# A change to a kernel

A Trainium2 kernel in raw Bass. Each change is traced through the code before it is run; then its result is given, and at the end why.

## The inputs

From the reference program:

~~~python
kernel_name = 'mk_adaln_attn_ffn_d1_seqx_r8_ba4d8b'
~~~

The reference program's inputs, by name, type and shape:

~~~text
x: float32 [8, 128, 512]
itok_B_0_23: int32 [8]
itok_B_4_50: int32 [8]
L0_cond_W: float32 [512, 512]
L0_cond_b: float32 [512]
L0_cond_lora_As: float32 [32, 512, 16]
L0_cond_lora_Bs: float32 [32, 16, 512]
L0_attn_scales_q: float32 [4, 4096]
L0_attn_scales_k: float32 [4, 1024]
L0_attn_scales_v: float32 [4, 1024]
L0_attn_scales_o: float32 [32, 512]
L0_attn_qw_q: int32 [512, 4096]
L0_attn_qw_k: int32 [512, 1024]
L0_attn_qw_v: int32 [512, 1024]
L0_attn_qw_o: int32 [4096, 512]
L0_cond2_A: float32 [64, 512, 16]
L0_cond2_B: float32 [64, 16, 512]
L0_ffn_gamma: float32 [512]
L0_ffn_beta: float32 [512]
L0_ffn_w1: float32 [512, 512]
L0_ffn_b1: float32 [512]
L0_ffn_w3: float32 [512, 512]
L0_ffn_b3: float32 [512]
~~~

## The kernel

This version passes the check below. Parts that the changes do not touch are left out, as marked.

~~~python
import concourse.bass as bass
from concourse import mybir
from contextlib import ExitStack
import numpy as np
# ... lines 5 to 10 stand in the diff
AX = mybir.AxisListType
P = 128
B = 8
D = 512
T = B * P
C = D // P
NH, NKV = 32, 8
REP = NH // NKV
R = 16
HALF = T // 2
HB = B // 2
ZERO = 8.0
# ... lines 23 to 28 stand in the diff
K_ID, K_COS, K_SIN, K_TRI, K_ONE, K_BLK = 0, P, 2 * P, 3 * P, 4 * P, 5 * P
K_MAG, K_PAR, K_END = K_BLK + B, K_BLK + B + 1, K_BLK + B + 3
def shape_constants():
    t = np.zeros((P, K_END), np.float32)
    t[:, K_ID:K_ID + P] = np.eye(P, dtype=np.float32)
    inv = (np.float32(1.0) / np.power(np.float32(10000.0), np.arange(0, P, 2, dtype=np.float32) / np.float32(P)))
    ang = (np.arange(P, dtype=np.float32)[None, :] * inv.astype(np.float32)[:, None]).astype(np.float32)
    t[:, K_COS:K_COS + P] = np.concatenate([np.cos(ang), np.cos(ang)], 0)
    t[:, K_SIN:K_SIN + P] = np.concatenate([-np.sin(ang), np.sin(ang)], 0)
# ... lines 38 to 44 stand in the diff
          low_a, low_b, gamma, beta, w1, b1, w3, b3, out):
    const_dram = nc.inline_tensor(shape_constants(), name="shape_constants").ap()
    ctx = ExitStack()
    with ctx:
        ctx.enter_context(nc.allow_non_contiguous_dma(reason="a bias of 512 values, one per partition"))
        def sb(name, shape, dt=F32):
            return ctx.enter_context(nc.sbuf_tensor(name, shape, dt))
        def sem(name):
            return ctx.enter_context(nc.semaphore(name))
        consts = sb("consts", [P, K_END])
        ident, ones = consts[:, K_ID:K_ID + P], consts[:, K_ONE:K_ONE + P]
        cos, sin = consts[:, K_COS:K_COS + P], consts[:, K_SIN:K_SIN + P]
        low_mask = consts[:, K_BLK:K_BLK + B]
# ... lines 58 to 63 stand in the diff
        h_hi = sb("h_hi", [P, C, T], F32R)
        h_lo = sb("h_lo", [P, C, T], F32R)
        ctx_hi = sb("ctx_hi", [P, 2, T], F32R)
        ctx_lo = sb("ctx_lo", [P, 2, T], F32R)
        wkv_i = sb("wkv_i", [P, 2, C, P], I32)
        wkv = sb("wkv", [P, 2, C, P], F32R)
        wq_i = sb("wq_i", [P, C, REP * P], I32)
        wq = sb("wq", [P, 2, C, P], F32R)
        wo_i = sb("wo_i", [P, 2, D], I32)
        wo = sb("wo", [P, 2, D], F32R)
        stage = sb("stage", [P, 4, HALF])
# ... lines 75 to 84 left out
        probs = sb("probs", [P, 2, 2, HALF])
# ... lines 86 to 98 left out
        rows = sb("rows", [P, 3, D])
        w_q = sb("w_q", [P, 4, D], BF16)
        y_qT = sb("y_qT", [P, 2, 2, C, P], BF16)
# ... lines 102 to 104 left out
        low_gT = sb("low_gT", [P, D])
# ... lines 106 to 114 left out
        nA = qT[:, 1, 0:C * P].rearrange("p (c n) -> p c n", c=C)
        nB = qT[:, 1, C * P:C * P + D]
        uT = kT[:, :]
        w_nat = [probs[:, i, j, :] for i in range(2) for j in range(2)] + [swap_q[:, 0, :], swap_q[:, 1, :], swap_k[:, 0, :], swap_k[:, 1, :]]
        w_rounded = [w_q[:, k, :] for k in range(4)] + [y_qT[:, m, k, :, :].rearrange("p c n -> p (c n)") for m in range(2) for k in range(2)]
        diag = probsT[:, :, :]
        sc_nat = rope_c[:, 0, :]
        so_nat = rope_c[0:NH, 1, :]
        low_h = kT[:, 0:2 * P]
        q_flat = qT[:, :, :].rearrange("p a (b i) -> p (a b) i", i=D)
# ... lines 125 to 131 stand in the diff
        var = sb("var", [P, B])
        std = sb("std", [P, B])
        rstd = sb("rstd", [P, 3, B])
        y_max = sb("y_max", [P, 2, B])
        y_scale = sb("y_scale", [P, 2, B])
        y_inv = sb("y_inv", [P, 2, B])
        pair = [ctx.enter_context(nc.psum_tensor(f"pair{n}", [P, 2, HALF], F32)) for n in range(3)]
        flow = [ctx.enter_context(nc.psum_tensor(f"flow{n}", [P, HALF], F32)) for n in range(2)]
        banks = [pair[n // 2][:, n % 2, :] for n in range(6)] + [flow[0][:, :], flow[1][:, :]]
        d_const, d_la, d_na, d_bias = sem("d_const"), sem("d_la"), sem("d_na"), sem("d_bias")
# ... lines 142 to 148 left out
        d_out = [sem("d_out0"), sem("d_out1")]
# ... lines 150 to 168 left out
        scores_done, negmax_done = sem("scores_done"), sem("negmax_done")
        exp_done, inv_done, probs_done = sem("exp_done"), sem("inv_done"), sem("probs_done")
        probsT_done, probsT_kept = sem("probsT_done"), sem("probsT_kept")
        pv_done, ctx_kept, ctx_split = sem("pv_done"), sem("ctx_kept"), sem("ctx_split")
        so_set, mask_made, table_set = sem("so_set"), sem("mask_made"), sem("table_set")
        lowh_done, lowh_kept, low_done = sem("lowh_done"), sem("lowh_kept"), sem("low_done")
        low_summed, low_mean, low_centred, low_scaled = sem("low_summed"), sem("low_mean"), sem("low_centred"), sem("low_scaled")
        squares_done = sem("squares_done")
        var_done, std_done, ln_done = sem("var_done"), sem("std_done"), sem("ln_done")
        scaled_done, b3_added = sem("scaled_done"), sem("b3_added")
# ... lines 179 to 191 stand in the diff
                  [(Q, 0), (O, 1), (Q, 1), (Q, 2), (Q, 3), (K, 2), (O, 2), (O, 3), (K, 3), (O, 0)],
                  [(Q, 0), (O, 1), (Q, 1), (Q, 2), (Q, 3), (V, 0), (V, 1), (O, 2), (O, 3), (V, 2), (O, 0)],
                  [(Q, 0), (O, 1), (Q, 1), (Q, 2), (Q, 3), (V, 3), (O, 2), (O, 3), (O, 0)]]
        STEPS = [(h, s) for h in range(REP) for s in PERIOD[h]]
        SKIPPED = 3
        def present(h, s, first, last):
            if first and h == 0 and s[0] == O and s[1] > 0:
                return False
            return not (last and (s[0] in (K, V) or s[0] == Q and h >= 2))
        def by_act(s):
# ... lines 202 to 229 left out
            if first:
                return None
            return [(t[0] - REP, t[1]) for t in STEPS if pair_of(*t) == pair_of(h, s, last)][-1]
        STEPS_LOOP = steps_by(NKV - 1, REP - 1, (O, 0), False, True)
        DRAINS_LOOP = drains_by(NKV - 1, REP - 1, (O, 0), False, True)
        Q_PAIRS = [pair[0], pair[1], pair[2], pair[0]]
        V_PAIRS = [pair[1], pair[2], pair[0], pair[1]]
        TAIL_PAIR = {1: 0, 2: 2, 3: 1}
        STRIP = 2 * R
        STRIPS = [slice(STRIP * q, STRIP * q + STRIP) for q in range(HB)]
# ... lines 240 to 251 stand in the diff
            body(0, True, False)
            with eng.Fori(1, NKV - 1) as g:
                body(g, False, False)
            body(NKV - 1, False, True)
        def wait(eng, s, n):
            if not isinstance(n, int) or n > 0:
                eng.wait_ge(s, n)
        half = [slice(0, HALF), slice(HALF, T)]
        def linear_bank(k):
            return banks[k]
# ... lines 262 to 269 left out
        def seq(b):
            return slice(b * P, (b + 1) * P)
# ... lines 272 to 277 left out
        def _(sp):
# ... lines 279 to 324 left out
            for m, row in enumerate((gamma, beta, b1)):
                sp.dma_start(rows[:, m, :], row.partition_broadcast(P)).then_inc(d_rows, 16)
# ... lines 327 to 352 left out
            for b in range(B):
                if b < LATE_OUT:
                    sp.wait_ge(out_made, b + 1)
                else:
                    sp.wait_ge(out_late, b - LATE_OUT + 1)
                sp.dma_start(out[b, :, :], y_out[:, b % 2, :]).then_inc(d_out[b % 2], 16)
            for s in d_out:
                sp.wait_ge(s, 16 * (B // 2))
        @block.gpsimd
        def _(pool):
            for c in range(C):
                pool.dma_start(W_nat[c], W[seq(c), :]).then_inc(d_w[c], 16)
# ... lines 365 to 369 left out
            pool.dma_start(bias_col[:, :], bias.rearrange("(c p) -> p c", p=P)).then_inc(d_bias, 16)
# ... lines 371 to 377 left out
            def early_part(table, source, into, f, done):
                pool.tensor_tensor(per_seq(into[:, f, :]), per_seq(source), on_each_seq(table), ALU.mult).then_inc(done, 1)
            def early_add(count, f, target, parts, done):
                pool.wait_ge(early_cos, count)
                pool.wait_ge(early_sin, count)
                pool.tensor_tensor(target[:, half[f]], parts[0][:, f, :], parts[1][:, f, :], ALU.add).then_inc(done, 1)
# ... lines 384 to 398 left out
            def body(g, first, last):
                for h in range(REP):
                    n = REP * g + h
                    ahead = not (last and h == 3)
                    def q_part(table, source, into, ready, done, f):
                        pool.wait_ge(*ready)
                        wait(pool, q_roped, 2 * n + f + 1)
                        pool.tensor_tensor(per_seq(into[:, f, :]), per_seq(source[:, f, :]), on_each_seq(table), ALU.mult).then_inc(done, 1)
# ... lines 407 to 411 left out
                    def q_add(f):
                        pool.wait_ge(q_cos, 2 * n + f + 1)
                        pool.wait_ge(q_sin, 2 * n + f + 1)
                        pool.tensor_tensor(qT[:, (h + 1) % 2, half[f]], rope_c[:, f, :], rope_s[:, f, :], ALU.add).then_inc(q_roped, 1)
                    def k_cosine(f):
                        pool.wait_ge(swapped_k, 32 * g + 32)
                        pool.tensor_tensor(per_seq(raw_k[:, f, :]), per_seq(raw_k[:, f, :]), on_each_seq(cos), ALU.mult).then_inc(k_cos, 1)
                    def k_sine(f):
                        pool.wait_ge(swapped_k, 32 * g + 32)
                        pool.tensor_tensor(per_seq(swap_k[:, f, :]), per_seq(swap_k[:, f, :]), on_each_seq(sin), ALU.mult).then_inc(k_sin, 1)
                    def k_add(f):
# ... lines 423 to 425 left out
                        pool.tensor_tensor(kT[:, half[f]], raw_k[:, f, :], swap_k[:, f, :], ALU.add).then_inc(k_roped, 1)
                    def normalise(f):
                        pool.wait_ge(inv_done, 2 * n + f + 1)
                        pr = per_seq(probs[:, 0, f, :])
                        pool.tensor_tensor(pr, pr, rowinv[:, f, :].unsqueeze(2).broadcast_to([P, HB, P]), ALU.mult).then_inc(probs_done, 1)
# ... lines 431 to 452 left out
                            k_add(1)
                    if ahead:
                        if not (first and h == 0):
                            pool.wait_ge(dve_drained, drains_by(g, h, (O, 3), first, last))
                        pool.tensor_copy(so_now[:, (h + 1) % 2:(h + 1) % 2 + 1, :], so_cols[:, bass.ds(n + 1, 1), :]).then_inc(so_set, 1)
                    if not (last and h >= 1):
                        copy_scale((h + 1) % 2, n + 3, q_scale_set)
                    if h == 0 and not last:
                        copy_scale(3, NH + NKV + 1 + g, v_scale_set)
            over_groups(pool, body)
# ... lines 463 to 480 stand in the diff
            def load_x(f):
                for b in range(HB * f, HB * f + HB):
                    act.dma_start(x_nat[b], x[b, :, :]).then_inc(d_x[b], 16)
            load_x(0)
            act.dma_start(consts[:, P:K_END], const_dram[:, P:K_END]).then_inc(d_tables, 16)
            load_x(1)
            def load_ff(k):
                act.dma_start(w_nat[k], (w1, w3)[k // C][seq(k % C), :]).then_inc(d_ff[k], 16)
            for k in range(C):
                load_ff(k)
            act.wait_ge(d_const, 16)
            act.activation(std[:, 0:1], ident[:, 0:1], ACT.Exp).then_inc(table_set, 1)
            def keep_x(b, bank):
                act.wait_ge(xT_done, b + 1)
                act.activation(accT[:, :, seq(b)], bank.rearrange("p (c n) -> p c n", c=C), ACT.Copy).then_inc(xT_act, 1)
            for c in range(0, C, 2):
                keep_x(c, banks[c])
                act.wait_ge(WT_done, c + 1)
                act.activation(WT[:, :, seq(c)], banks[4 + c].rearrange("p (c n) -> p c n", c=C), ACT.Copy).then_inc(WT_act, 1)
            def keep_weights(k):
                m, oc = k // C, k % C
                act.wait_ge(ffT_done, k // 2 + 1)
                act.activation(ffT[:, m, :, oc * P:(oc + 2) * P].rearrange("p c (k n) -> p c k n", k=2),
                               banks[7 - k // 2 % 2].bitcast(BF16).rearrange("p (k c n) -> p c k n", k=2, c=C),
                               ACT.Copy).then_inc(ffT_kept, 1)
            def keep_upper(k):
                f, c = k // C, k % C
                act.wait_ge(lin_done, k + 1)
                act.activation(h_hi[:, c, half[f]], linear_bank(k), ACT.Identity, bias=bias_col[:, c:c + 1]).then_inc(hi_made, 1)
# ... lines 510 to 520 left out
            def dequant(dst, src, made):
                act.activation(dst, src, ACT.Copy, bias=-ZERO).then_inc(made, 1)
# ... lines 523 to 529 left out
            def early(kind, u, f, n=0):
                act.wait_ge(early_proj, 4 * u + 1)
                act.activation(early_home(kind, f), banks[0], ACT.Copy,
                               scale=sc_now[:, scale_slot(kind, n), 0:1]).then_inc(early_first, 1)
            def early_wide(kind, u, into, n=0):
                act.wait_ge(early_proj, 4 * u + 1)
                act.activation(flat(raw(kind)[:, :, :]), flat(into[:, :, :]), ACT.Copy,
                               scale=sc_now[:, scale_slot(kind, n), 0:1]).then_inc(early_first, 1)
            def exps(n, f, bank):
                act.wait_ge(negmax_done, 2 * n + f + 1)
                for b in range(HB):
                    e = act.activation(probs[:, 0, f, seq(b)], bank[:, seq(b)], ACT.Exp,
                                       bias=negmax[:, f, b:b + 1], accum_out=rowsum[:, f, b:b + 1])
# ... lines 543 to 554 left out
            for m in range(2):
                act.wait_ge(ffrow_done, m + 1)
                act.activation(ff_row[:, m, :], banks[4 + m], ACT.Copy).then_inc(ffrow_kept, 1)
# ... lines 558 to 562 left out
            act.activation(low_bT[:, :, :], banks[7].rearrange("p (c n) -> p c n", c=C), ACT.Copy).then_inc(lowT_kept, 1)
            act.wait_ge(lowT_done, 2)
            act.activation(low_aT[:, :], banks[4], ACT.Copy).then_inc(lowT_kept, 1)
# ... lines 566 to 571 left out
            for f in range(2):
                act.wait_ge(vT_done, f + 1)
                act.activation(v_now[:, HB * f:HB * f + HB, :], per_seq(banks[4 + f]), ACT.Copy).then_inc(v_kept, 1)
            def body(g, first, last):
                for h in range(REP):
                    n = REP * g + h
                    def drain_first(kind, n):
                        act.wait_ge(step_done, steps_by(g, h, (kind, 0), first, last))
                        act.activation(flat(raw(kind)[:, :, :]), flat(pair[pair_of(h, (kind, 0), last)][:, :, :]), ACT.Copy,
                                       scale=sc_now[:, scale_slot(kind, h), 0:1]).then_inc(act_drained, 1)
                    def keep_turned(f):
                        act.wait_ge(probsT_done, 2 * n + f + 1)
                        act.activation(probsT[:, f, :], flow[f][:, :], ACT.Copy).then_inc(probsT_kept, 1)
                    def keep_values(turned, f):
                        act.wait_ge(vT_done, 2 * turned + f + 1)
                        act.activation(v_now[:, HB * f:HB * f + HB, :], per_seq(flow[f][:, :]), ACT.Copy).then_inc(v_kept, 1)
                    def keep_upper_context(f):
                        act.wait_ge(pv_done, 2 * n + f + 1)
                        act.activation(ctx_hi[:, h % 2, half[f]], flow[f][:, :], ACT.Copy).then_inc(ctx_kept, 1)
# ... lines 591 to 626 left out
            act.activation(low_sum[:, 1:2], low_sum[:, 0:1], ACT.Copy, scale=-1.0 / D).then_inc(low_mean, 1)
            act.wait_ge(low_mean, 1)
            act.activation(low_aT[:, :], low_aT[:, :], ACT.Identity, bias=low_sum[:, 1:2]).then_inc(low_centred, 1)
            act.activation(std[:, 0:1], ident[:, 0:1], ACT.Sqrt).then_inc(table_set, 1)
            act.wait_ge(d_rows, 64)
            for c in range(C):
                act.wait_ge(lowh_done, HB * (c + 1))
                act.activation(accT[:, c, :], accT[:, c, :], ACT.Identity, bias=b3_col[:, c:c + 1]).then_inc(b3_added, 1)
            for k in range(HB, B):
                act.wait_ge(low_done, k + 1)
                act.activation((rope_c, rope_s)[k % 2][:, k // 2 % 2, :], banks[LOW_ORDER[k]], ACT.Square, accum_out=squares[:, k - HB:k - HB + 1]).then_inc(squares_done, 1)
            act.wait_ge(var_done, 1)
            act.activation(std[:, :], var[:, :], ACT.Sqrt).then_inc(std_done, 1)
# ... lines 640 to 689 stand in the diff
            def link(ins):
                own[0] += 1
                ins.then_inc(dve_own, 1)
                dve.wait_ge(dve_own, own[0])
            dve.wait_ge(d_const, 16)
            dve.tensor_copy(ident_b[:, :], ident).then_inc(consts_made, 1)
            def quantise_weights(k):
                m, c = k // C, k % C
                src, scale, inv = w_nat[k], ff_scale[:, m, c:c + 1], ff_inv[:, m, c:c + 1]
                dve.wait_ge(d_ff[k], 16)
                link(dve.tensor_reduce(inv, src, AX.X, ALU.max, apply_absolute_value=True))
                link(dve.tensor_scalar(scale, inv, 1.0 / QMAX, TINY, ALU.mult, ALU.max))
                link(dve.reciprocal(inv, scale))
                link(dve.tensor_scalar(src, src, inv, MAGIC, ALU.mult, ALU.add))
                link(dve.tensor_scalar(src, src, MAGIC + QMAX, MAGIC - QMAX, ALU.min, ALU.max))
                dve.tensor_scalar(w_rounded[k], src, MAGIC, None, ALU.subtract).then_inc(ffq_made, 1)
                dve.tensor_scalar(diag[:, m, seq(c)], ident, scale, None, ALU.mult).then_inc(diag_made, 1)
            def keep_x(b, bank):
                dve.wait_ge(xT_done, b + 1)
                dve.tensor_copy(accT[:, :, seq(b)], bank.rearrange("p (c n) -> p c n", c=C)).then_inc(xT_dve, 1)
            for c in range(1, C, 2):
                keep_x(c, banks[c])
                dve.wait_ge(WT_done, c + 1)
                dve.tensor_copy(WT[:, :, seq(c)], banks[4 + c].rearrange("p (c n) -> p c n", c=C)).then_inc(WT_dve, 1)
            def keep_scales():
                dve.wait_ge(scT_done, 1)
                dve.tensor_scalar(sc_cols[:, 0:NH, :], banks[6][:, 0:P].rearrange("p (g h) -> p h g", g=C), SCALE, None, ALU.mult).then_inc(scT_kept, 1)
# ... lines 717 to 722 left out
            def keep_lora_rows(f):
                dve.wait_ge(u_done, f + 1)
                dve.tensor_tensor(per_seq(uT[:, half[f]]), per_seq(banks[4 + f]),
                                  lora_mask[:, HB * f:HB * f + HB].unsqueeze(2).broadcast_to([P, HB, P]),
                                  ALU.mult).then_inc(u_kept, 1)
            def keep_rest(k):
                f, c = k // C, k % C
                dve.wait_ge(hi_made, k + 1)
                dve.scalar_tensor_tensor(out=h_lo[:, c, half[f]], in0=linear_bank(k), scalar=bias_col[:, c:c + 1],
                                         in1=h_hi[:, c, half[f]], op0=ALU.add, op1=ALU.subtract).then_inc(lo_made, 1)
            dve.wait_ge(d_tables, 16)
            dve.tensor_scalar(lora_mask[:, :], low_mask, 2.0, None, ALU.mult).then_inc(mask_made, 1)
# ... lines 735 to 751 left out
            def early_groups(kind, u, f, n=0):
                into = early_home(kind, f)
                dve.wait_ge(early_first, u + 1)
                for j in range(1, C):
# ... lines 756 to 758 left out
                    dve.scalar_tensor_tensor(out=into, in0=banks[j], scalar=sc_now[:, scale_slot(kind, n), j:j + 1], in1=into,
                                             op0=ALU.mult, op1=ALU.add).then_inc(early_added, 1)
            def early_wide(kind, u, pairs, n=0):
                into = flat(raw(kind)[:, :, :])
                dve.wait_ge(early_first, u + 1)
                for j in range(1, C):
# ... lines 765 to 767 left out
                    dve.scalar_tensor_tensor(out=into, in0=flat(pairs[j][:, :, :]), scalar=sc_now[:, scale_slot(kind, n), j:j + 1],
                                             in1=into, op0=ALU.mult, op1=ALU.add).then_inc(early_added, 1)
            def maxima(n, f, last_head=False):
                dve.wait_ge(scores_done, 2 * n + f + 1)
                dve.tensor_reduce(negmax[:, f, :], per_seq(score_bank(f, last_head)), AX.X, ALU.max, negate=True).then_inc(negmax_done, 1)
# ... lines 773 to 785 left out
            def body(g, first, last):
                for h in range(REP):
# ... lines 788 to 791 left out
                    def drain(kind, j):
# ... lines 793 to 801 left out
                        dve.scalar_tensor_tensor(out=into, in0=flat(pair[pair_of(h, (kind, j), last)][:, :, :]),
                                                 scalar=sc_now[:, scale_slot(kind, h), j:j + 1], in1=into,
                                                 op0=ALU.mult, op1=ALU.add).then_inc(dve_drained, 1)
                    def add_output(c):
# ... lines 806 to 812 left out
                        a = accT[:, c, :]
                        dve.scalar_tensor_tensor(out=a, in0=flat(pair[pair_of(h, (O, c), last)][:, :, :]),
                                                 scalar=so_now[:, (h if c == 0 else h - 1) % 2, c:c + 1],
                                                 in1=a, op0=ALU.mult, op1=ALU.add).then_inc(dve_drained, 1)
# ... lines 817 to 843 left out
                    if last and h == 0:
                        dve.tensor_reduce(low_sum[:, 0:1], low_aT[:, :], AX.X, ALU.add).then_inc(low_summed, 1)
# ... lines 846 to 855 left out
            for i, c in enumerate(range(1, C)):
                dve.wait_ge(step_done, STEPS_LOOP + i + 1)
                dve.wait_ge(dve_drained, drains_by(NKV - 1, REP - 1, (O, c), False, True))
                a = accT[:, c, :]
                dve.scalar_tensor_tensor(out=a, in0=flat(pair[TAIL_PAIR[c]][:, :, :]), scalar=so_now[:, (NH - 1) % 2, c:c + 1],
                                         in1=a, op0=ALU.mult, op1=ALU.add).then_inc(dve_drained, 1)
            dve.wait_ge(lowh_done, HB * C)
            dve.tensor_tensor(low_h.rearrange("p (j n) -> p j n", j=2), flow[0][:, 0:2 * P].rearrange("p (j n) -> p j n", j=2),
                              parity.unsqueeze(2).broadcast_to([P, 2, P]), ALU.mult).then_inc(lowh_kept, 1)
            evens = [LOW_ORDER[k] for k in range(HB)]
            for k, b in enumerate(evens):
                dve.wait_ge(low_done, k + 1)
# ... lines 868 to 873 stand in the diff
                    link(ins)
            by_parity = var[:, :].rearrange("p (q j) -> p j q", j=2)
            dve.tensor_scalar(by_parity[:, 0, :], moments[:, :, 1].rearrange("p (q j) -> p j q", j=2)[:, 0, :], EPS, None, ALU.add)
            dve.wait_ge(squares_done, HB)
            link(dve.tensor_scalar(by_parity[:, 1, :], squares[:, :], 1.0 / D, EPS, ALU.mult, ALU.add))
            dve.tensor_scalar(rstd[:, 2, :], var[:, :], 0.5, None, ALU.mult).then_inc(var_done, 1)
            dve.wait_ge(std_done, 1)
            link(dve.reciprocal(rstd[:, 0, :], std[:, :]))
            link(dve.tensor_tensor(rstd[:, 1, :], rstd[:, 0, :], rstd[:, 0, :], ALU.mult))
            link(dve.tensor_tensor(rstd[:, 1, :], rstd[:, 1, :], rstd[:, 2, :], ALU.mult))
# ... lines 884 to 937 stand in the diff
            def turn_x(b, bank):
                pe.wait_ge(d_x[b], 16)
                for c in range(C):
                    mm = pe.transpose(bank[:, seq(c)], x_nat[b][:, seq(c)], ident)
                mm.then_inc(xT_done, 1)
            def lora_rows(f):
                for c in range(C):
                    mm = pe.matmul(banks[4 + f], lA[:, c, :], accT[:, c, half[f]], start=(c == 0), stop=(c == C - 1))
                mm.then_inc(u_done, 1)
            for o in range(C):
                turn_x(o, banks[o])
                pe.wait_ge(d_w[o], 16)
                for c in range(C):
                    mm = pe.transpose(banks[4 + o][:, seq(c)], W_nat[o][:, seq(c)], ident)
                mm.then_inc(WT_done, 1)
            def turn_scales():
                pe.wait_ge(xT_act, 4)
                pe.wait_ge(d_sc, 64)
                pe.transpose(banks[6][:, 0:P], sc_nat[:, 0:P], ident)
                for j in range(2):
                    a = P + C * NKV * j
                    pe.transpose(banks[6][:, a:a + C * NKV], sc_nat[0:C * NKV, (1 + j) * P:(2 + j) * P],
                                 ident[0:C * NKV, 0:C * NKV])
                for c in range(C):
                    a = P + 2 * C * NKV + NH * c
                    mm = pe.transpose(banks[6][:, a:a + NH], so_nat[:, seq(c)], ident[0:NH, 0:NH])
                mm.then_inc(scT_done, 1)
            def turn_weights(k):
# ... lines 966 to 969 left out
                for i in range(2):
                    for c in range(C):
                        mm = pe.transpose(bank[:, (i * C + c) * P:(i * C + c + 1) * P], w_rounded[k + i][:, seq(c)], ident_b[:, :])
                mm.then_inc(ffT_done, 1)
            def linear(k):
                f, o = k // C, k % C
                for c in range(C):
                    pe.matmul(linear_bank(k), WT[:, c, seq(o)], accT[:, c, half[f]], start=(c == 0), stop=False)
            def linear_lora(k):
                f, o = k // C, k % C
                pe.wait_ge(u_kept, f + 1)
                pe.matmul(linear_bank(k), lB[:, seq(o)], uT[:, half[f]], start=False, stop=True).then_inc(lin_done, 1)
# ... lines 982 to 1014 left out
            def scores(f, par, bank):
                pe.matmul(bank, ident_b[:, :], on_each_seq(tri_b[:, :]), start=True, stop=False)
                for b in range(HB):
                    t = seq(HB * f + b)
                    mm = pe.matmul(bank[:, seq(b)], qT[:, par, t], kT[:, t], start=False, stop=(b == HB - 1))
                mm.then_inc(scores_done, 1)
            def turn_values(f, bank):
                for b in range(HB):
                    mm = pe.transpose(bank[:, seq(b)], raw_v[:, f, seq(b)], ident)
                mm.then_inc(vT_done, 1)
            def double_step(into, w, upper, lower):
                for f in range(2):
                    pe.matmul(into[:, f, :], w, upper[:, half[f]], start=True, stop=False)
                    mm = pe.matmul(into[:, f, :], w, lower[:, half[f]], start=False, stop=True)
                mm.then_inc(step_done, 1)
            def early_wide(kind, j, into):
                w = wkv[:, 1, j, :] if kind == V else wq[:, 1, j, :]
                for f in range(2):
                    pe.matmul(into[:, f, :], w, h_hi[:, j, half[f]], start=True, stop=False)
                    mm = pe.matmul(into[:, f, :], w, h_lo[:, j, half[f]], start=False, stop=True)
                mm.then_inc(early_proj, 1)
# ... lines 1036 to 1060 left out
            for c in range(C):
                mm = pe.transpose(banks[7][:, seq(c)], nB[:, seq(c)], ident)
            mm.then_inc(lowT_done, 1)
            pe.wait_ge(ffrow_kept, 2)
            for c in range(C):
                mm = pe.transpose(banks[4][:, seq(c)], nA[:, c, :], ident)
            mm.then_inc(lowT_done, 1)
# ... lines 1068 to 1089 left out
            def body(g, first, last):
                for h in range(REP):
# ... lines 1092 to 1110 left out
                    def output(c):
# ... lines 1112 to 1118 left out
                        double_step(pair[pair_of(h, (O, c), last)], wo[:, slot, seq(c)], ctx_hi[:, slot, :], ctx_lo[:, slot, :])
                    def turn_probs(f):
# ... lines 1121 to 1123 left out
                        for b in range(HB):
                            mm = pe.transpose(flow[f][:, seq(b)], probs[:, 0, f, seq(b)], ident)
                        mm.then_inc(probsT_done, 1)
                    def context(f):
# ... lines 1128 to 1130 left out
                        for b in range(HB):
                            mm = pe.matmul(flow[f][:, seq(b)], v_now[:, HB * f + b, :], probsT[:, f, seq(b)],
                                           start=(b == 0), stop=(b == HB - 1), skip_group_check=True)
                        mm.then_inc(pv_done, 1)
# ... lines 1135 to 1198 left out
            for c in range(1, C):
# ... lines 1200 to 1202 left out
                double_step(pair[TAIL_PAIR[c]], wo[:, slot, seq(c)], ctx_hi[:, slot, :], ctx_lo[:, slot, :])
            for c in range(C):
                pe.wait_ge(dve_drained, DRAINS_LOOP + c)
                for q in range(HB):
                    mm = pe.matmul(flow[0][STRIPS[q], 0:2 * P], low_bT[:, c, STRIPS[q]], accT[:, c, two_seqs(q)],
                                   start=(c == 0), stop=(c == C - 1), skip_group_check=True)
                    mm.then_inc(lowh_done, 1)
            pe.wait_ge(lowh_kept, 1)
            pe.wait_ge(low_centred, 1)
            for b in LOW_ORDER:
                pe.matmul(banks[b], low_h[STRIPS[b // 2], seq(b % 2)], low_aT[STRIPS[b // 2], :],
                          start=True, stop=True).then_inc(low_done, 1)
# ... lines 1215 to 1267 stand in the diff
        'L0_ffn_beta', 'L0_ffn_w1', 'L0_ffn_b1', 'L0_ffn_w3', 'L0_ffn_b3']
def kernel(**inputs):
    import concourse.bacc as bacc
    from concourse.bass_utils import run_bass_kernel_spmd
    nc = bacc.Bacc("TRN2", target_bir_lowering=False, num_devices=1)
    arrays, args = {}, []
    for name in _INS:
        a = np.ascontiguousarray(inputs[name])
        arrays[f"in_{name}"] = a
        args.append(nc.dram_tensor(f"in_{name}", a.shape, mybir.dt.from_np(a.dtype), kind="ExternalInput").ap())
# ... lines 1278 to 1281 left out
~~~

## The check

Each version is built for the chip and then run in the instruction-level simulator with its race detector on. The run must end, and the outputs must be finite and agree with the reference within bounds. A version can fail by a data race, a semaphore race, a deadlock, NaN or inf, wrong values, a read of memory that it has not written, or a refusal by the build. The simulator fills memory that was never written with NaN and refuses most reads of bytes that still belong to an earlier tile. The race detector takes semaphore waits and drains, with what follows from them, as order. Queue order serves between TensorE's matmuls and transposes, except in the row-tile case below; on another engine it does not order a compute instruction's write after an earlier compute instruction's read, whatever the distance. It also counts as data races, when nothing orders them, two engines on one PSUM bank and 32-partition quadrant, reads included; two matmuls from different row tiles of one tiling mode into one bank and quadrant; and two Pool instructions in which different Q7 cores both read or both write the same 16 partitions, the cores being counted from each operand's start partition. A wait on an engine's compute instruction covers its earlier compute instructions. Most reads of SBUF or PSUM bytes last written under another tensor's name are refused, padding included.

## Change 1, to the kernel above

~~~diff
--- before.py
+++ after.py
@@ -5,6 +5,7 @@
 F32 = mybir.dt.float32
 F32R = mybir.dt.float32r
 BF16 = mybir.dt.bfloat16
+F16 = mybir.dt.float16
 I32 = mybir.dt.int32
 ALU = mybir.AluOpType
 ACT = mybir.ActivationFunctionType
@@ -23,6 +24,8 @@
 SCALE = float(1.0 / np.sqrt(np.float32(P)))
 MASKED = -3.0e38
 MAGIC = 12582912.0
+HALF_ZERO = 1536.0
+HALF_MAGIC = MAGIC + 26112.0
 QMAX = 127.0
 EPS = 1e-5
 TINY = 1e-8
@@ -38,7 +41,7 @@
     t[:, K_TRI:K_TRI + P] = np.where(np.arange(P)[:, None] >= np.arange(P)[None, :], 0.0, MASKED)
     t[:, K_ONE:K_ONE + P] = 1.0
     t[:, K_BLK:K_BLK + B] = np.arange(P)[:, None] // R == np.arange(B)[None, :]
-    t[:, K_MAG] = MAGIC
+    t[:, K_MAG] = HALF_MAGIC
     t[:, K_PAR:K_PAR + 2] = np.arange(P)[:, None] // R % 2 == np.arange(2)[None, :]
     return t
 def build(nc, x, ids_a, ids_b, W, bias, lora_a, lora_b, sc_q, sc_k, sc_v, sc_o, qw_q, qw_k, qw_v, qw_o,
@@ -58,6 +61,7 @@
         magic = consts[:, K_MAG:K_MAG + 1]
         parity = consts[:, K_PAR:K_PAR + 2]
         ident_b = sb("ident_b", [P, P], BF16)
+        ident_h = sb("ident_h", [P, P], F16)
         tri_b = sb("tri_b", [P, P], BF16)
         lora_mask = sb("lora_mask", [P, B])
         accT = sb("accT", [P, C, T])
@@ -125,7 +129,6 @@
         y_ln = eight
         resid = [q_flat[:, b, :] for b in range(4)] + [WT[:, b, :] for b in range(4)]
         y_tmp, y_h, y_g, y_out = (raw_q, raw_k), rope_c, rope_s, probsT
-        y_q = w_q[:, :, :].rearrange("p (m s) n -> p m s n", m=2)
         ids = sb("ids", [1, 2, B], I32)
         stats = sb("stats", [P, B, 6])
         moments = sb("moments", [P, B, 2])
@@ -179,13 +182,12 @@
         resT_done, res_kept = sem("resT_done"), sem("res_kept")
         top_found = [sem("y1_top_found"), sem("y2_top_found")]
         rounded = [sem("y1_rounded"), sem("y2_rounded")]
-        clipped = [sem("y1_clipped"), sem("y2_clipped")]
-        yq_made = [sem("y1q_made"), sem("y2q_made")]
         yT_done = [sem("y1T_done"), sem("y2T_done")]
         yT_kept = [sem("y1T_kept"), sem("y2T_kept")]
         ff_done = [sem("ff1_done"), sem("ff2_done")]
         ff_scaled = [sem("ff1_scaled"), sem("ff2_scaled")]
-        b1_added, b1_late, gelu_done = sem("b1_added"), sem("b1_late"), sem("gelu_done")
+        b1_added, gelu_done = sem("b1_added"), sem("gelu_done")
+        stats_done, half_made = sem("stats_done"), sem("half_made")
         out_made, out_late = sem("out_made"), sem("out_late")
         Q, K, V, O = "q", "k", "v", "o"
         PERIOD = [[(Q, 0), (O, 1), (Q, 1), (Q, 2), (Q, 3), (K, 0), (O, 2), (O, 3), (K, 1), (O, 0)],
@@ -240,12 +242,14 @@
         LOW_ORDER = [2 * q + j for j in range(2) for q in range(HB)]
         def two_seqs(q):
             return slice(2 * q * P, (2 * q + 2) * P)
-        SCALED, RESID = banks[0], [banks[7], banks[1], banks[6]]
-        LATE_B1, LATE_OUT = B - 2, B - 3
+        SCALED, RESID = [banks[0], banks[2]], banks[4]
+        LATE_OUT = 5
         def turned_rows(m, b):
-            return banks[2 + b % 2][:, m * C * P // 2:(m + 1) * C * P // 2].bitcast(BF16)
+            return banks[1 + 2 * (b % 2)][:, m * C * P // 2:(m + 1) * C * P // 2].bitcast(F16)
         def layer_bank(m, b):
-            return banks[((4, 5), (1, 6))[m][b % 2]]
+            return banks[((5, 5), (6, 7))[m][b % 2]]
+        def rounded_rows(m, b):
+            return y_tmp[m][:, b % 2, :].bitcast(F16).rearrange("p (n h) -> p n h", h=2)[:, :, 0]
         def score_bank(f, last_head):
             return pair[2][:, f, :] if last_head else flow[f][:, :]
         def over_groups(eng, body):
@@ -463,18 +467,29 @@
             pool.wait_ge(d_rows, 64)
             pool.wait_ge(low_centred, 1)
             pool.tensor_tensor(low_gT[:, :], low_aT[:, :], rows[:, 0, :], ALU.mult).then_inc(low_scaled, 1)
-            for i in range(2, LATE_OUT + 5):
-                if i < LATE_B1 + 2:
-                    b = i - 2
-                    pool.wait_ge(ff_scaled[0], b + 1)
-                    pool.tensor_tensor(y_h[:, b % 2, :], y_h[:, b % 2, :], rows[:, 2, :], ALU.add).then_inc(b1_added, 1)
-                if i >= 5:
-                    b = i - 5
-                    pool.wait_ge(res_kept, b + 1)
-                    pool.wait_ge(ff_scaled[1], b + 1)
-                    if b >= 2:
-                        pool.wait_ge(d_out[b % 2], 16 * (b // 2))
-                    pool.tensor_tensor(y_out[:, b % 2, :], probs[:, 0, b % 2, :], resid[b], ALU.add).then_inc(out_made, 1)
+            pool.tensor_copy(ident_h[:, :], ident).then_inc(half_made, 1)
+            def add_bias(b):
+                pool.wait_ge(ff_scaled[0], b + 1)
+                pool.tensor_tensor(y_h[:, b % 2, :], y_h[:, b % 2, :], rows[:, 2, :], ALU.add).then_inc(b1_added, 1)
+            def add_residual(b):
+                pool.wait_ge(ff_scaled[1], b + 1)
+                pool.wait_ge(res_kept, b + 1)
+                if b >= 2:
+                    pool.wait_ge(d_out[b % 2], 16 * (b // 2))
+                pool.tensor_tensor(y_out[:, b % 2, :], probs[:, 0, b % 2, :], resid[b], ALU.add).then_inc(out_made, 1)
+            add_bias(0)
+            add_bias(1)
+            add_bias(2)
+            add_bias(3)
+            add_bias(4)
+            add_bias(5)
+            add_residual(0)
+            add_bias(6)
+            add_residual(1)
+            add_bias(7)
+            add_residual(2)
+            add_residual(3)
+            add_residual(4)
         @block.scalar
         def _(act):
             act.dma_start(consts[:, 0:P], const_dram[:, 0:P]).then_inc(d_const, 16)
@@ -640,50 +655,69 @@
             act.activation(y_inv[:, 1, 0:1], ident[:, 0:1], ACT.Gelu).then_inc(table_set, 1)
             def keep_residual(b):
                 act.wait_ge(resT_done, b + 1)
-                act.activation(resid[b], RESID[b % 3], ACT.Copy).then_inc(res_kept, 1)
+                act.activation(resid[b], RESID, ACT.Copy).then_inc(res_kept, 1)
             def keep_yT(m, b):
                 act.wait_ge(yT_done[m], b + 1)
-                act.activation(y_qT[:, m, b % 2, :, :],
-                               turned_rows(m, b).rearrange("p (c n) -> p c n", c=C),
-                               ACT.Copy).then_inc(yT_kept[m], 1)
-            def round_rows(m, b, src):
+                act.activation(y_qT[:, m, b % 2, :, :], turned_rows(m, b).rearrange("p (c n) -> p c n", c=C),
+                               ACT.Copy, bias=-HALF_ZERO).then_inc(yT_kept[m], 1)
+            def round_rows(m, b):
                 act.wait_ge(top_found[m], b + 1)
-                if b >= 2:
-                    act.wait_ge(yq_made[m], b - 1)
+                src = y_g[:, b % 2, :] if m else y_ln[b]
                 act.activation(y_tmp[m][:, b % 2, :], src, ACT.Identity, bias=magic,
                                scale=y_inv[:, m, b:b + 1]).then_inc(rounded[m], 1)
-            def take_magic(m, b):
-                act.wait_ge(clipped[m], b + 1)
+            def gelu_rows(b):
+                act.wait_ge(b1_added, b + 1)
                 if b >= 2:
-                    act.wait_ge(yT_done[m], b - 1)
-                act.activation(y_q[:, m, b % 2, :], y_tmp[m][:, b % 2, :], ACT.Copy, bias=-MAGIC).then_inc(yq_made[m], 1)
-            def gelu_rows(b):
-                if b < LATE_B1:
-                    act.wait_ge(b1_added, b + 1)
-                else:
-                    act.wait_ge(b1_late, b - LATE_B1 + 1)
-                if b >= 2:
-                    act.wait_ge(top_found[1], b - 1)
                     act.wait_ge(rounded[1], b - 1)
                 act.activation(y_g[:, b % 2, :], y_h[:, b % 2, :], ACT.Gelu).then_inc(gelu_done, 1)
-            for i in range(B + 3):
-                if i < B:
-                    round_rows(0, i, y_ln[i])
-                if i < 3:
-                    for b in range(3 * i, min(3 * i + 3, B)):
-                        keep_residual(b)
-                if 2 <= i < B + 2:
-                    gelu_rows(i - 2)
-                if i >= 3:
-                    round_rows(1, i - 3, y_g[:, (i - 3) % 2, :])
-                if i < B:
-                    take_magic(0, i)
-                if i >= 3:
-                    take_magic(1, i - 3)
-                if i < B:
-                    keep_yT(0, i)
-                if i >= 3:
-                    keep_yT(1, i - 3)
+            keep_residual(0)
+            round_rows(0, 0)
+            keep_residual(1)
+            keep_yT(0, 0)
+            round_rows(0, 1)
+            keep_residual(2)
+            round_rows(0, 2)
+            keep_yT(0, 1)
+            round_rows(0, 3)
+            keep_yT(0, 2)
+            keep_residual(3)
+            round_rows(0, 4)
+            gelu_rows(0)
+            keep_yT(0, 3)
+            round_rows(0, 5)
+            gelu_rows(1)
+            round_rows(1, 0)
+            keep_yT(0, 4)
+            keep_residual(4)
+            round_rows(1, 1)
+            gelu_rows(2)
+            keep_yT(0, 5)
+            keep_yT(1, 0)
+            round_rows(0, 6)
+            gelu_rows(3)
+            round_rows(1, 2)
+            keep_residual(5)
+            keep_yT(1, 1)
+            keep_yT(0, 6)
+            round_rows(0, 7)
+            gelu_rows(4)
+            round_rows(1, 3)
+            keep_yT(0, 7)
+            keep_yT(1, 2)
+            gelu_rows(5)
+            round_rows(1, 4)
+            keep_yT(1, 3)
+            keep_residual(6)
+            gelu_rows(6)
+            round_rows(1, 5)
+            keep_yT(1, 4)
+            round_rows(1, 6)
+            gelu_rows(7)
+            keep_yT(1, 5)
+            keep_residual(7)
+            round_rows(1, 7)
+            keep_yT(1, 6)
+            keep_yT(1, 7)
         @block.vector
         def _(dve):
             own = [0]
@@ -868,6 +902,8 @@
                 ins = dve.bn_stats(stats[:, b, :], banks[b])
                 if k == HB - 1:
                     link(ins)
+                else:
+                    ins.then_inc(stats_done, 1)
             for b in evens:
                 ins = dve.bn_aggr(moments[:, b, :], stats[:, b, :])
                 if b == evens[-1]:
@@ -884,54 +920,74 @@
             link(dve.tensor_scalar(rstd[:, 1, :], rstd[:, 1, :], -1.0, 1.5, ALU.mult, ALU.add))
             link(dve.tensor_tensor(rstd[:, 0, :], rstd[:, 0, :], rstd[:, 1, :], ALU.mult))
             dve.wait_ge(d_rows, 64)
-            def find_top(m, b, src):
+            def norm(b):
+                dve.wait_ge(scaled_done, b + 1)
+                dve.scalar_tensor_tensor(out=y_ln[b], in0=SCALED[b % 2], scalar=rstd[:, 0, b:b + 1], in1=rows[:, 1, :],
+                                         op0=ALU.mult, op1=ALU.add).then_inc(ln_done, 1)
+            def find_top(m, b):
+                if m:
+                    dve.wait_ge(gelu_done, b + 1)
+                else:
+                    dve.wait_ge(ln_done, b + 1)
                 top = y_max[:, m, b:b + 1]
-                link(dve.tensor_reduce(top, src, AX.X, ALU.max, apply_absolute_value=True))
+                link(dve.tensor_reduce(top, y_g[:, b % 2, :] if m else y_ln[b], AX.X, ALU.max, apply_absolute_value=True))
                 link(dve.tensor_scalar(y_scale[:, m, b:b + 1], top, 1.0 / QMAX, TINY, ALU.mult, ALU.max))
                 dve.reciprocal(y_inv[:, m, b:b + 1], y_scale[:, m, b:b + 1]).then_inc(top_found[m], 1)
-            def clip(m, b):
-                dve.wait_ge(rounded[m], b + 1)
-                t = y_tmp[m][:, b % 2, :]
-                dve.tensor_scalar(t, t, MAGIC + QMAX, MAGIC - QMAX, ALU.min, ALU.max).then_inc(clipped[m], 1)
-            def scale_product(m, b, out):
+            def scale_product(m, b):
                 dve.wait_ge(ff_done[m], b + 1)
+                if m and 2 <= b < LATE_OUT + 2:
+                    dve.wait_ge(out_made, b - 1)
+                out = probs[:, 0, b % 2, :] if m else y_h[:, b % 2, :]
                 dve.scalar_tensor_tensor(out=out, in0=layer_bank(m, b), scalar=y_scale[:, m, b:b + 1],
                                          in1=ff_row[:, m, :], op0=ALU.mult, op1=ALU.mult).then_inc(ff_scaled[m], 1)
-            def norm(b):
-                dve.wait_ge(scaled_done, b + 1)
-                dve.scalar_tensor_tensor(out=y_ln[b], in0=SCALED, scalar=rstd[:, 0, b:b + 1], in1=rows[:, 1, :],
-                                         op0=ALU.mult, op1=ALU.add).then_inc(ln_done, 1)
-                dve.wait_ge(ln_done, b + 1)
-                find_top(0, b, y_ln[b])
+            def add_residual(b):
+                dve.wait_ge(ff_scaled[1], b + 1)
+                dve.wait_ge(res_kept, b + 1)
+                dve.wait_ge(d_out[b % 2], 16 * (b // 2))
+                dve.tensor_tensor(y_out[:, b % 2, :], probs[:, 0, b % 2, :], resid[b], ALU.add).then_inc(out_late, 1)
             norm(0)
-            for i in range(B + 5):
-                if 2 <= i < B + 2:
-                    b = i - 2
-                    if b >= 2:
-                        dve.wait_ge(gelu_done, b - 1)
-                    scale_product(0, b, y_h[:, b % 2, :])
-                    if b >= LATE_B1:
-                        dve.wait_ge(ff_scaled[0], b + 1)
-                        dve.tensor_tensor(y_h[:, b % 2, :], y_h[:, b % 2, :], rows[:, 2, :], ALU.add).then_inc(b1_late, 1)
-                if i >= 5:
-                    b = i - 5
-                    if 2 <= b < LATE_OUT + 2:
-                        dve.wait_ge(out_made, b - 1)
-                    scale_product(1, b, probs[:, 0, b % 2, :])
-                    if b >= LATE_OUT:
-                        dve.wait_ge(ff_scaled[1], b + 1)
-                        dve.wait_ge(res_kept, b + 1)
-                        dve.wait_ge(d_out[b % 2], 16 * (b // 2))
-                        dve.tensor_tensor(y_out[:, b % 2, :], probs[:, 0, b % 2, :], resid[b], ALU.add).then_inc(out_late, 1)
-                if 3 <= i < B + 3:
-                    dve.wait_ge(gelu_done, i - 2)
-                    find_top(1, i - 3, y_g[:, (i - 3) % 2, :])
-                if i + 1 < B:
-                    norm(i + 1)
-                if i < B:
-                    clip(0, i)
-                if 3 <= i < B + 3:
-                    clip(1, i - 3)
+            find_top(0, 0)
+            norm(1)
+            norm(2)
+            find_top(0, 1)
+            norm(3)
+            find_top(0, 2)
+            norm(4)
+            find_top(0, 3)
+            scale_product(0, 0)
+            find_top(0, 4)
+            norm(5)
+            scale_product(0, 1)
+            find_top(0, 5)
+            find_top(1, 0)
+            scale_product(0, 2)
+            find_top(1, 1)
+            norm(6)
+            scale_product(0, 3)
+            find_top(0, 6)
+            find_top(1, 2)
+            norm(7)
+            scale_product(0, 4)
+            find_top(0, 7)
+            find_top(1, 3)
+            scale_product(0, 5)
+            scale_product(1, 0)
+            find_top(1, 4)
+            scale_product(0, 6)
+            scale_product(1, 1)
+            find_top(1, 5)
+            scale_product(0, 7)
+            find_top(1, 6)
+            scale_product(1, 2)
+            scale_product(1, 3)
+            find_top(1, 7)
+            scale_product(1, 4)
+            scale_product(1, 5)
+            add_residual(5)
+            scale_product(1, 6)
+            add_residual(6)
+            scale_product(1, 7)
+            add_residual(7)
         @block.tensor
         def _(pe):
             pe.wait_ge(d_const, 16)
@@ -1215,53 +1271,85 @@
             def scaled_product(b):
                 if b == 0:
                     pe.wait_ge(low_scaled, 1)
-                    pe.wait_ge(var_done, 1)
+                if b < 2:
+                    pe.wait_ge(stats_done, b + 1)
                 else:
-                    pe.wait_ge(ln_done, b)
-                pe.matmul(SCALED, low_h[STRIPS[b // 2], seq(b % 2)], low_gT[STRIPS[b // 2], :], start=True, stop=True).then_inc(scaled_done, 1)
+                    pe.wait_ge(ln_done, b - 1)
+                pe.matmul(SCALED[b % 2], low_h[STRIPS[b // 2], seq(b % 2)], low_gT[STRIPS[b // 2], :], start=True, stop=True).then_inc(scaled_done, 1)
             def turn_residual(b):
                 if b == 0:
                     pe.wait_ge(b3_added, C)
-                if b >= 3:
-                    pe.wait_ge(res_kept, b - 2)
+                    pe.wait_ge(stats_done, 3)
+                else:
+                    pe.wait_ge(res_kept, b)
                 for c in range(C):
-                    mm = pe.transpose(RESID[b % 3][:, seq(c)], accT[:, c, seq(b)], ident)
+                    mm = pe.transpose(RESID[:, seq(c)], accT[:, c, seq(b)], ident)
                 mm.then_inc(resT_done, 1)
             def turn_rows(m, b):
-                pe.wait_ge(yq_made[m], b + 1)
-                if b >= 2:
-                    pe.wait_ge(yT_kept[m], b - 1)
+                if m == 0 and b == 0:
+                    pe.wait_ge(half_made, 1)
+                pe.wait_ge(rounded[m], b + 1)
                 for c in range(C):
-                    mm = pe.transpose(turned_rows(m, b)[:, seq(c)], y_q[:, m, b % 2, seq(c)], ident_b[:, :])
+                    mm = pe.transpose(turned_rows(m, b)[:, seq(c)], rounded_rows(m, b)[:, seq(c)], ident_h[:, :])
                 mm.then_inc(yT_done[m], 1)
             def layer(m, b):
                 pe.wait_ge(yT_kept[m], b + 1)
-                if b >= 2:
-                    pe.wait_ge(ff_scaled[m], b - 1)
+                if m == 0 and b >= 1:
+                    pe.wait_ge(ff_scaled[0], b)
+                if m == 1 and b >= 2:
+                    pe.wait_ge(ff_scaled[1], b - 1)
                 for c in range(C):
                     mm = pe.matmul(layer_bank(m, b), y_qT[:, m, b % 2, c, :], ffT[:, m, c, :],
                                    start=(c == 0), stop=(c == C - 1))
                 mm.then_inc(ff_done[m], 1)
             scaled_product(0)
-            for b in range(3):
-                turn_residual(b)
+            turn_residual(0)
             scaled_product(1)
-            for i in range(B + 3):
-                if i + 2 < B:
-                    scaled_product(i + 2)
-                if i < 2:
-                    for b in range(3 * i + 3, min(3 * i + 6, B)):
-                        turn_residual(b)
-                if i < B:
-                    turn_rows(0, i)
-                if i >= 3:
-                    turn_rows(1, i - 3)
-                if i < B:
-                    layer(0, i)
-                if i == 3:
-                    pe.wait_ge(res_kept, B)
-                if i >= 3:
-                    layer(1, i - 3)
+            scaled_product(2)
+            turn_residual(1)
+            scaled_product(3)
+            turn_rows(0, 0)
+            scaled_product(4)
+            turn_residual(2)
+            layer(0, 0)
+            turn_rows(0, 1)
+            turn_residual(3)
+            turn_rows(0, 2)
+            scaled_product(5)
+            layer(0, 1)
+            scaled_product(6)
+            turn_rows(0, 3)
+            scaled_product(7)
+            layer(0, 2)
+            turn_rows(0, 4)
+            turn_residual(4)
+            layer(0, 3)
+            turn_rows(1, 0)
+            turn_rows(0, 5)
+            turn_residual(5)
+            layer(0, 4)
+            layer(1, 0)
+            turn_rows(0, 6)
+            turn_rows(1, 1)
+            layer(0, 5)
+            turn_rows(1, 2)
+            layer(1, 1)
+            turn_rows(0, 7)
+            layer(0, 6)
+            turn_rows(1, 3)
+            turn_residual(6)
+            layer(0, 7)
+            layer(1, 2)
+            turn_rows(1, 4)
+            layer(1, 3)
+            turn_rows(1, 5)
+            turn_residual(7)
+            layer(1, 4)
+            turn_rows(1, 6)
+            layer(1, 5)
+            turn_rows(1, 7)
+            layer(1, 6)
+            layer(1, 7)
 _INS = ['x', 'itok_B_0_23', 'itok_B_4_50', 'L0_cond_W', 'L0_cond_b', 'L0_cond_lora_As', 'L0_cond_lora_Bs',
         'L0_attn_scales_q', 'L0_attn_scales_k', 'L0_attn_scales_v', 'L0_attn_scales_o', 'L0_attn_qw_q',
         'L0_attn_qw_k', 'L0_attn_qw_v', 'L0_attn_qw_o', 'L0_cond2_A', 'L0_cond2_B', 'L0_ffn_gamma',
~~~

### Trace

1. The diff in order.
- New dtype F16. New constants `HALF_ZERO = 1536.0` and `HALF_MAGIC = MAGIC + 26112.0`; the `K_MAG` column now holds `HALF_MAGIC`.
- New SBUF tile `ident_h` [128,128] F16 (256 B per partition). The view `y_q` is dropped.
- Semaphores `clipped`, `yq_made` and `b1_late` are removed; `stats_done` and `half_made` are added.
- Banks: `SCALED` is 0 and 2, `RESID` is 4, `turned_rows` uses 1 and 3, `layer_bank` uses 5 for m=0 and 6 or 7 for m=1.
- Pool makes `ident_h`; its bias and residual adds are in an explicit list.
- ACT drops `take_magic`, adds a bias of -1536 in `keep_yT`, and gets an explicit order.
- DVE drops `clip`, increments `stats_done` on three `bn_stats`, and gets an explicit order.
- PE transposes the fp16 low halves and gets an explicit order. `turn_rows` loses its `yT_kept` wait.

2. Is the fp16 reading of the rounded word sound? 12582912 is 0x4B400000, and 26112 is 0x6600, so a rounded word is 0x4B406600 + n. Its low half, 0x6600 + n, is fp16 with exponent 2^10 and a step of 1: 1536 + n. The scale puts |n| at 127 or less, inside 1024..2048, so no clip is needed. The low half comes from `"p (n h) -> p n h", h=2)[:, :, 0]`, 512 elements with step 2. `keep_yT` subtracts 1536, leaving integers that bf16 holds exactly. The numbers agree.

3. Are the transpose operands legal? Input, identity and output are all F16. The output is unit step with runs of 128, so every pair is an aligned word, the form the Trainium skill's PSUM page gives as landing at its own addresses. A PSUM read by ScalarE may have any dtype. `ident_h` is written by Pool under its own name, and `turn_rows(0, 0)` waits on `half_made`. Pool's source `ident` is covered, because `low_centred` follows ACT's wait on `d_const`.

4. Does the first use of each bank follow the old readers? `LOW_ORDER` is 0,2,4,6,1,3,5,7, and DVE reads banks 0, 2, 4, 6.
- `scaled_product(0)` into bank 0 waits `stats_done` 1, `scaled_product(1)` into bank 2 waits 2, and `turn_residual(0)` into bank 4 waits 3. These match k = 0, 1, 2.
- Banks 1, 3, 5 and 7 are read by ACT's `Square`, ahead of every `round_rows`; a wait on `rounded` covers them.
- Bank 6 is read by the linked `bn_stats`, ahead of the DVE work that leads to `top_found[1]`.
- Row tiles: `scaled_product(b)` from b=2 waits `ln_done` b-1, which is `norm(b-2)` on the same bank.
All of these are ordered.

5. Does `round_rows` overwrite `y_tmp` rows still being transposed? On ACT `round_rows(0, 2)` follows `keep_yT(0, 0)`, `round_rows(0, 6)` follows `keep_yT(0, 4)`, and `round_rows(1, 7)` follows `keep_yT(1, 5)`. Each `keep_yT` waited for that transpose. This closes, and `y_qT` likewise: `keep_yT(0, 2)` waits on a transpose that PE issues after `layer(0, 0)`.

6. Does DVE overwrite `y_h` before gelu has read it? `scale_product(0, 2)` follows `find_top(1, 0)`, which waits `gelu_done` 1; `scale_product(0, 7)` follows `find_top(1, 5)`, which waits 6. The gelu output `y_g` is guarded by `rounded[1]` b-1, and `find_top`'s earlier read is behind that through `top_found`. No hazard there.

7. Is there a cycle in the new orders? First trips: `scaled_product(3)` waits `ln_done` 2, and DVE reaches `norm(1)` with no need of it. `scaled_product(7)` waits `ln_done` 6, that is `norm(5)`, which sits behind `scale_product(0, 0)`; PE issued `layer(0, 0)` earlier. Middle: `layer(0, 3)` waits `ff_scaled[0]` 3, behind `find_top(1, 0)`, which needs gelu 0, which needs Pool's first bias. Last: `layer(1, 7)` waits `ff_scaled[1]` 6, and DVE gets there from `layer(1, 5)`. No cycle appears.

8. The two layers share the transposed banks. `turned_rows(m, b)` is `banks[1 + 2 * (b % 2)][:, m * C * P // 2:...]`: m=0 takes columns 0..255 and m=1 columns 256..511 of the same bank. The question is whether PE can write one half while ACT reads the other.
- Bank 1 in PE order: (0,0), (0,2), (0,4), (1,0), (0,6), (1,2), and so on.
- (0,2) follows `layer(0, 0)`, which waits `yT_kept[0]` 1. (0,4) follows `layer(0, 2)`, which waits 3. Both close.
- (1,0) comes after (0,4). The PE lines between are `turn_residual(4)` and `layer(0, 3)`, waiting `res_kept` 4 and `yT_kept[0]` 4 (plus `ff_scaled[0]` 3). The read of (0,4) makes `yT_kept[0]` 5, so neither covers it.

9. Could `rounded[1]` cover that read instead? `turn_rows(1, 0)` waits `rounded[1]` 1, met by `round_rows(1, 0)`. ACT's list is `round_rows(1, 0)`, then `keep_yT(0, 4)`: the read stands after the increment. In the other direction, `keep_yT(0, 4)` waits only `yT_done[0]` 5, already met by `turn_rows(0, 4)`. So ACT's read of bank 1, columns 0..255, and PE's write of bank 1, columns 256..511, have no order over all four quadrants. Both become ready when `round_rows(1, 0)` ends. The Trainium skill's PSUM page states that disjoint columns of one bank and quadrant still collide.

10. Is it an isolated slip? `turn_rows(1, 2)` waits `rounded[1]` 3, while `keep_yT(0, 6)` on bank 1 stands after `round_rows(1, 2)`, and PE's preceding `layer(0, 5)` waits only 6. `turn_rows(1, 3)` against `keep_yT(0, 7)` on bank 3 has the same form. By contrast `turn_rows(1, 1)` is covered through `layer(1, 0)`, since `keep_yT(1, 0)` follows `keep_yT(0, 5)`.

11. Weighing: the arithmetic, operands, buffer reuse and progress hold. The pair from steps 8 and 9 is unordered on every schedule and likely to overlap in time. The forecast is a data race on PSUM bank 1, between `turn_rows(1, 0)` and `keep_yT(0, 4)`.

Verdict before the run: it fails with a data race (chance of passing: 6 in 100).

### Result

The version failed with a data race.

~~~text
PsumBankConflict: PSUM bank conflict (core 0): PE WRITE(pair0) and the earlier Activation READ(pair0) both use PSUM bank 1, partitions 0-31, and nothing orders them: the earlier instruction is Activation instruction #602 and engine PE is only synchronized with Activation instructions through #601.
Prior Instruction I-1697 : ACT Activation wait:S[y1T_done]>=5 out=[dt.bfloat16@y_qT_set:[[2048, 128], [1, 512]]] in=[dt.float16@pair0_set+1024:[[2048, 128], [1, 512]], -1536, 1, 0] func=ActivationFunctionType.Copy  update:S[y1T_kept]++1
Current Instruction I-4339 :  PE Matmult wait:S[y2_rounded]>=1 out=[dt.float16@pair0_set+1536:[[2048, 128], [1, 128]]] in=[dt.float16@ident_h_set:[[128, 128], [1, 128]], dt.float16@raw_k_set:[[2048, 128], [2, 128]]] start_tensor_calc=True stop_tensor_calc=True is_transpose=True tile_size=(128, 128) tile_position=(0, 0) 
~~~

## Trying a fix

Steps 8 to 10 found this. The current matmul is `turn_rows(1, 0)` (`y2_rounded` 1), writing pair0+1536; the earlier read, Activation #602 (`y1T_done` 5), is `keep_yT(0, 4)`. PE's wait reaches only #601, `round_rows(1, 0)`. PE needs `yT_kept[0]` 5; likewise 7 and 8 later.

~~~diff
--- before.py
+++ after.py
@@ -1290,4 +1290,6 @@
                     pe.wait_ge(half_made, 1)
                 pe.wait_ge(rounded[m], b + 1)
+                if m == 1 and b < 4:
+                    pe.wait_ge(yT_kept[0], b + 5)
                 for c in range(C):
                     mm = pe.transpose(turned_rows(m, b)[:, seq(c)], rounded_rows(m, b)[:, seq(c)], ident_h[:, :])
~~~

The waits for 5, 6, 7 and 8 place `turn_rows(1, 0)` to `turn_rows(1, 3)` after the layer-0 reads of their banks; later ones follow `layer(1, b - 2)`. Each awaited `keep_yT(0, b + 4)` needs only transposes PE has already issued, and the rounds and gelus before it need only earlier layers, so no cycle appears. The remaining risk is a second fault that the race hid, in left-out lines or values; a pass is likely. Chance of passing: 90 in 100.

The patched version passed the check.

The run confirms that with the waits for 5, 6, 7 and 8 the patched version passes, so step 10's later pairs are ordered and no deadlock shows; it was not run on a chip. The patch cures the fault. The wait at `b` 1 adds no order, since `layer(1, 0)` already covers that read. The overlap it takes away between `turn_rows(1, b)` and `keep_yT(0, b + 4)`, at `b` 0, 2 and 3, is the collision itself. ACT's list is another place: each `keep_yT(0, b + 4)` before `round_rows(1, b)` (not run).

## Why change 1 failed

The deciding rule, from the message and the Trainium skill's PSUM page, is that two engines on one bank and quadrant conflict even at disjoint columns. The page measured `PSUM_COLLISION` with wrong reads on trn2, so a chip is harmed if the two overlap in time.

The earlier kernel shared banks too; there PE's `layer(0, i)` waited for `keep_yT(0, i)` before the next trip's `turn_rows(1, i - 2)` wrote that bank.

The trace in hindsight. The forecast before the first run was right, with the right pair; steps 8 and 9 decided it. Step 9's sentence that both become ready when `round_rows(1, 0)` ends says more than the waits give: on PE the turn also stands behind `layer(0, 3)`, which waits `ff_scaled[0]` 3. The missing order does not depend on it. Recounted: 0x6600 as fp16 1536, `ln_done` 6 as `norm(5)`. The further pairs of step 10 hold on the printed lines, but the failing run stopped earlier; the patched version orders them with the same wait. Its pass bears out step 7's absence of a cycle, with waits added to the order that step 7 traced.

To carry over. When two pipelines share a PSUM bank by column halves and the per-engine order is rewritten, check for each write that some wait covers the other half's last read: an increment placed just before that read does not.
